# A change to a kernel

A Trainium2 kernel in raw Bass. Each change is traced through the code before it is run; then its result is given, and at the end why.

## The inputs

The reference program's inputs, by name, type and shape:

~~~text
x: float32 [16, 128, 256]
ctx_2048: float32 [16, 128, 256]
mask_BxS2_bk0: bool [16, 128]
L0_ffn_router_w: float32 [256, 16]
L0_ffn_router_b: float32 [16]
L0_ffn_expert_w: float32 [256, 256]
L0_ffn_expert_b: float32 [256]
L1_ffn_w_r: float32 [256]
L1_ffn_b_r: float32 []
L1_ffn_w1: float32 [256, 1024]
L1_ffn_b1: float32 [1024]
L1_ffn_w2: float32 [1024, 256]
L1_ffn_b2: float32 [256]
~~~

## The kernel

This version passes the check below. Parts that the changes do not touch are left out, as marked.

~~~python
from contextlib import ExitStack
import concourse.bass as bass
from concourse import mybir
F32 = mybir.dt.float32
BF16 = mybir.dt.bfloat16
I32 = mybir.dt.int32
U8 = mybir.dt.uint8
ALU = mybir.AluOpType
ACT = mybir.ActivationFunctionType
AX = mybir.AxisListType
P = 128
NB = 16
D = 256
NH = 8
C = P // NH
Q = 32
NU = NB // 2
STEPS = 2 * NH
NE = 16
KE = NB * P // NE
KT = P // 2
DF = 4 * D
NF = DF // P
NG = 4
EPS = 1e-5
MASKED = -1e30
SLOTS = 3
QROWS = 6 * C
SROWS = QROWS + 2
DIGITS = 15
DIGITS_A_TURN = 5
def build_program(nc, x, ctx_2048, mask, router_w, router_b, expert_w, expert_b,
                  w_r, b_r, w1, b1, w2, b2, out):
    with ExitStack() as stack:
        def sb(name, shape, dt=F32):
            return stack.enter_context(nc.sbuf_tensor(name, shape, dt))
        def bank(name):
            return stack.enter_context(nc.psum_tensor(name, [P, 512], F32))
        def sem(name):
            return stack.enter_context(nc.semaphore(name))
        q_parts_dram = nc.dram_tensor("q_parts_dram", (NU, 3, C, NH, 2 * D), BF16, kind="Internal").ap()
        k_parts_dram = nc.dram_tensor("k_parts_dram", (NU, 3, C, NH, 2 * D), BF16, kind="Internal").ap()
        xs = sb("xs", [P, NB, D])
        ctx = sb("ctx", [P, NB, D])
        ctx_stage = sb("ctx_stage", [P, 2, D])
        x_stage = sb("x_stage", [P, 2, D])
        x_new = sb("x_new", [P, 2, D])
        x_new3 = sb("x_new3", [P, 2, D])
# ... lines 49 to 53 left out
        probs = sb("probs", [P, 4, 512])
        mv0 = sb("mv0", [P, 2, 2])
        st = sb("st", [P, 2, 6])
        var16 = sb("var16", [P, 2])
        rstd_q = sb("rstd_q", [P, 2])
        minus_half = sb("minus_half", [P, 2])
        qn = sb("qn", [P, 2, D])
        q_rest = sb("q_rest", [P, 2 * D])
        q_parts = sb("q_parts", [P, 3, 2 * D], BF16)
        k_rest = sb("k_rest", [P, 2 * D])
        k_parts = sb("k_parts", [P, 3, 2 * D], BF16)
        row_max = sb("row_max", [P, 2, 2, NH])
        neg_max = sb("neg_max", [NH, 2, 2, D], BF16)
        low = sb("low", [P, 1])
        high = sb("high", [P, 1])
        num_low = sb("num_low", [P, 2, D])
        sum_high = sb("sum_high", [P, 2, D])
# ... lines 71 to 163 left out
        pick_t_psum = t1_bank[:, 0:P // 2].bitcast(BF16)
        names = """passed kept w_ones x_loaded ctx_loaded staged parts_written stacks_loaded w_small w_big mask_loaded consts_dma
        iota_done ident_done consts_done ones_done k_high k_rest k_mid k_split q_ready q_high q_rest q_mid q_split stats_q var_q root_q
        var1 root1 values_ready even_taken div_step bn1
        scores_ready max_done scorest_ready exp_done pv_done max_t ctx_t vt_done neg_hi neg_done
# ... lines 169 to 173 left out
        s = {n: sem("s_" + n) for n in names}
        neg_loaded = [sem("s_neg_loaded0"), sem("s_neg_loaded1")]
        block = stack.enter_context(nc.Block())
        def is_first(u):
            return isinstance(u, int) and u == 0
        def is_n(u, n):
            return isinstance(u, int) and u == n
        def wait_apart(eng, semaphore, value):
            eng.wait_ge(semaphore, value)
            eng.sem_inc(s["passed"], 1)
        @block.sync
        def _(sp):
            x_rows = x.rearrange("b c n -> c b n")
            ctx_rows = ctx_2048.rearrange("b c n -> c b n")
            def load_stage(u):
                if not is_first(u):
                    sp.wait_ge(s["ctx_t"], u)
                    sp.wait_ge(s["k_split"], u)
                    sp.wait_ge(s["q_split"], u)
                sp.dma_start(ctx_stage[:, :, :], ctx_rows[:, bass.ds(2 * u, 2), :]).then_inc(s["staged"], 16)
                sp.dma_start(x_stage[:, :, :], x_rows[:, bass.ds(2 * u, 2), :]).then_inc(s["staged"], 16)
            def write_k_parts(u):
                sp.wait_ge(s["k_split"], u + 1)
                for part in range(3):
                    sp.dma_start(k_parts_dram[u, part].rearrange("d h n -> h d n"),
                                 k_parts[:, part, :]).then_inc(s["parts_written"], 16)
            def write_q_parts(u):
                sp.wait_ge(s["q_split"], u + 1)
                for part in range(3):
                    sp.dma_start(q_parts_dram[u, part].rearrange("d h n -> h d n"),
                                 q_parts[:, part, :]).then_inc(s["parts_written"], 16)
            def load_stacks(u, reused):
                slot = u % SLOTS
                wait_apart(sp, s["parts_written"], 96 * (u + 1))
                if not is_first(u):
                    wait_apart(sp, s["stacks_loaded"], 96 * u)
                if reused:
                    wait_apart(sp, s["scorest_ready"], STEPS * (u - SLOTS + 1))
                k_rows = k_parts_dram[u].rearrange("p d h n -> (p d) (h n)")
                q_rows = q_parts_dram[u].rearrange("p d h n -> p d (h n)")
                k_to = k_stack[:, slot].rearrange("p h b n -> p (h b n)")
                q_to = q_stack[:, slot].rearrange("p h b n -> p (h b n)")
                n = NH * 2 * D
                sp.dma_start(k_to[0:3 * C], k_rows).then_inc(s["stacks_loaded"], 16)
                sp.dma_start(k_to[3 * C:5 * C], k_rows[0:2 * C]).then_inc(s["stacks_loaded"], 16)
                sp.dma_start(k_to[5 * C:6 * C], k_rows[0:C]).then_inc(s["stacks_loaded"], 16)
                sp.dma_start(q_to[0:3 * C], q_rows[0:1].to_broadcast([3, C, n])).then_inc(s["stacks_loaded"], 16)
                sp.dma_start(q_to[3 * C:5 * C], q_rows[1:2].to_broadcast([2, C, n])).then_inc(s["stacks_loaded"], 16)
                sp.dma_start(q_to[5 * C:6 * C], q_rows[2]).then_inc(s["stacks_loaded"], 16)
            def load_neg_max(u, i):
                wait_apart(sp, s["neg_done"], 2 * u + i + 1)
                for part in range(2):
                    sp.dma_start(q_stack[QROWS + part:QROWS + part + 1, u % SLOTS, :, i, :],
                                 neg_max[:, i, part, :]).then_inc(neg_loaded[i], 16)
            def load_small():
                for half in range(2):
                    sp.dma_start(wr_moving[:, half, 0:D], expert_w[half * P:(half + 1) * P, :]).then_inc(s["w_small"], 16)
                    sp.dma_start(wr_moving[:, half, D:D + NE], router_w[half * P:(half + 1) * P, :]).then_inc(s["w_small"], 16)
                for dst, row in ((eb_rows[:, 0:D], expert_b), (eb_rows[:, D:D + NE], router_b),
                                 (wr_rows[:, :], w_r), (b2_rows[:, :], b2)):
                    sp.dma_start(dst, row.rearrange("(a n) -> a n", a=1).to_broadcast([P, row.shape[0]])).then_inc(s["w_small"], 16)
                sp.dma_start(br_rows[:, :], b_r.to_broadcast([P, 1])).then_inc(s["w_small"], 16)
                with nc.allow_non_contiguous_dma(reason="1024 single biases, one per partition and block"):
                    sp.dma_start(b1s[:, :], b1.rearrange("(k p) -> p k", p=P)).then_inc(s["w_big"], 16)
            load_stage(0)
            sp.dma_start(mask_u8[:, :, :], mask.rearrange("(a b) m -> a b m", a=1).to_broadcast([P, NB, P])).then_inc(s["mask_loaded"], 16)
            sp.wait_ge(s["ones_done"], 1)
            sp.dma_start(k_stack[QROWS:SROWS].rearrange("p s h b n -> p (s h) (b n)"),
                         ones_bf[:, :].unsqueeze(1).to_broadcast([2, SLOTS * NH, 2 * D])).then_inc(s["w_ones"], 16)
            write_k_parts(0)
            write_q_parts(0)
            load_stage(1)
            load_stacks(0, False)
            write_k_parts(1)
            write_q_parts(1)
            load_stage(2)
            load_stacks(1, False)
            sp.dma_start(xs[:, :, :], x_rows).then_inc(s["x_loaded"], 16)
            load_small()
            sp.dma_start(ctx[:, :, :], ctx_rows).then_inc(s["ctx_loaded"], 16)
            def unit(u, more_stage, more_parts, more_max, reused):
                load_neg_max(u, 1)
                if more_parts:
                    write_k_parts(u + 2)
                    write_q_parts(u + 2)
                    if more_stage:
                        load_stage(u + 3)
                    load_stacks(u + 2, reused)
                if more_max:
                    load_neg_max(u + 1, 0)
            unit(0, True, True, True, False)
            unit(1, True, True, True, True)
            with sp.Fori(2, NU - 3) as u:
                unit(u, True, True, True, True)
            unit(NU - 3, False, True, True, True)
            unit(NU - 2, False, False, True, True)
            unit(NU - 1, False, False, False, True)
            sp.wait_ge(s["scorest_ready"], STEPS * NU)
            sp.dma_start(w1s, w1.rearrange("(k p) f -> p k f", p=P)).then_inc(s["w_big"], 16)
            sp.dma_start(w2s, w2.rearrange("(k p) f -> p k f", p=P)).then_inc(s["w_big"], 16)
            def store(t):
                sp.wait_ge(s["f_out"], 2 * t + 2)
                sp.dma_start(out.rearrange("b t n -> t b n")[:, bass.ds(2 * t, 2), :],
                             out_rows[:, bass.ds(2 * t, 2), :]).then_inc(s["out_stored"], 16)
            with sp.Fori(0, NU) as t:
                store(t)
            sp.wait_ge(s["out_stored"], 16 * NU)
        @block.gpsimd
        def _(pool):
            pool.iota(free_i[:, :], pattern=[[1, P]], base=0, channel_multiplier=0).then_inc(s["iota_done"], 1)
            pool.wait_ge(s["iota_done"], 1)
            pool.iota(part_i[:, :], pattern=[[0, 1]], base=0, channel_multiplier=1).then_inc(s["iota_done"], 1)
            pool.wait_ge(s["ones_done"], 1)
            def rest_k(u):
                wait_apart(pool, s["k_high"], u + 1)
                pool.tensor_tensor(k_rest[:, :], ctx_stage[:, :, :].rearrange("p b n -> p (b n)"), k_parts[:, 0, :],
                                   ALU.subtract).then_inc(s["k_rest"], 1)
            def low_k(u):
                wait_apart(pool, s["k_mid"], u + 1)
                pool.tensor_tensor(k_parts[:, 2, :], k_rest[:, :], k_parts[:, 1, :], ALU.subtract).then_inc(s["k_split"], 1)
            def rest_q(u):
                wait_apart(pool, s["q_high"], u + 1)
                pool.tensor_tensor(q_rest[:, :], qn[:, :, :].rearrange("p b n -> p (b n)"), q_parts[:, 0, :],
                                   ALU.subtract).then_inc(s["q_rest"], 1)
            def low_q(u):
                wait_apart(pool, s["q_mid"], u + 1)
                pool.tensor_tensor(q_parts[:, 2, :], q_rest[:, :], q_parts[:, 1, :], ALU.subtract).then_inc(s["q_split"], 1)
            def inverse_root(dst, variance, work, factor, known, summed, ready, n):
                wait_apart(pool, s[known], n + 1)
                pool.tensor_scalar(work, variance, EPS, factor, ALU.add, ALU.mult).then_inc(s[summed], 1)
                wait_apart(pool, s[summed], n + 1)
                pool.tensor_tensor(dst, work, minus_half[:, 0:dst.shape[1]], ALU.pow).then_inc(s[ready], 1)
            def root_q(u):
                inverse_root(rstd_q[:, :], mv0[:, :, 1], var16[:, :], float(C), "stats_q", "var_q", "root_q", u)
            def root_rows(b, i):
                inverse_root(rstd[:, i:i + 1], mv[:, i, 1:2], var_eps[:, i:i + 1], 1.0, "stats1", "var1", "root1", b)
            def keep_rows(rows, b, i):
                pool.tensor_copy(xs[:, b, :], rows[:, i, :]).then_inc(s["kept"], 1)
            def fill_values(b, u, i, first):
                if not first:
                    pool.wait_ge(s["pv_done"], NH * (b - 1))
                wait_apart(pool, s["vt_done"], u + 1)
                for odd in range(2):
                    from_ = vt[:, b, :, :].rearrange("p k (q o c) -> p k q o c", q=NH // 2, o=2)[:, :, :, odd, :]
                    ins = pool.tensor_copy(values_ones[:, i, :, :, odd, odd * C:odd * C + C], from_)
                ins.then_inc(s["values_ready"], 1)
            root_q(0)
            root_q(1)
            fill_values(0, 0, 0, True)
            rest_k(2)
            root_q(2)
            def unit(u, first, parts, more_parts, last):
                if parts:
                    low_k(u + 2)
                    rest_q(u + 2)
                fill_values(2 * u + 1, u, 1, first)
                if parts:
                    low_q(u + 2)
                if not first:
                    root_rows(2 * u - 1, 1)
                    keep_rows(x_new, 2 * u - 1, 1)
                if not last:
                    fill_values(2 * u + 2, u + 1, 0, False)
                root_rows(2 * u, 0)
                keep_rows(x_new, 2 * u, 0)
                if more_parts:
                    rest_k(u + 3)
                    root_q(u + 3)
            unit(0, True, True, True, False)
            with pool.Fori(1, NU - 3) as u:
# ... lines 344 to 349 left out
            def c_roots(t):
                for i in range(2):
                    inverse_root(rstd[:, i:i + 1], mv[:, i, 1:2], var_eps[:, i:i + 1], 1.0,
                                 "c_stats", "c_var", "c_root", 2 * t + i)
# ... lines 354 to 374 left out
        def _(dve):
# ... lines 376 to 381 left out
            def link(ins):
                k[0] += 1
                ins.then_inc(s["consts_done"], 1)
                dve.wait_ge(s["consts_done"], k[0])
            dve.tensor_copy(free_f[:, :], free_i[:, :])
            link(dve.tensor_copy(part_f[:, :], part_i[:, :]))
            dve.tensor_scalar(ident[:, :], free_f[:, :], part_f[:, 0:1], None, ALU.is_equal).then_inc(s["ident_done"], 1)
            dve.wait_ge(s["ident_done"], 1)
            def stats_q(u):
                if not is_first(u):
                    dve.wait_ge(s["q_split"], u)
                dve.wait_ge(s["staged"], 32 * (u + 1))
                for i in range(2):
                    dve.bn_stats(st[:, i, :], x_stage[:, i, :]).then_inc(s["bn_q"], 1)
                wait_apart(dve, s["bn_q"], 2 * u + 2)
                dve.bn_aggr(mv0[:, 0, :], st[:, 0, :])
                dve.bn_aggr(mv0[:, 1, :], st[:, 1, :]).then_inc(s["stats_q"], 1)
            stats_q(0)
            link(dve.tensor_scalar(earlier[:, :], free_f[:, :], part_f[:, 0:1], None, ALU.is_lt))
            dve.tensor_copy(ident_bf[:, :], ident[:, :])
            link(dve.tensor_scalar(work_i[:, :], free_i[:, :], 15, None, ALU.bitwise_and))
            link(dve.tensor_scalar(work_p[:, 0:1], part_i[:, :], 15, None, ALU.bitwise_and))
            link(dve.tensor_scalar(work_p[:, 1:2], part_i[:, :], 4, None, ALU.logical_shift_right))
            dve.tensor_copy(free_lo[:, :], work_i[:, :])
            dve.tensor_copy(part_lo[:, :], work_p[:, 0:1])
            link(dve.tensor_scalar(half_i[:, :], work_p[:, 1:2], 1, None, ALU.bitwise_and))
            link(dve.tensor_copy(high[:, :], half_i[:, :]))
            dve.tensor_scalar(low[:, :], high[:, :], -1.0, 1.0, ALU.mult, ALU.add)
            link(dve.tensor_copy(part_hi[:, :], work_p[:, 1:2]))
            link(dve.tensor_scalar(work_i[:, :], free_i[:, :], 4, None, ALU.logical_shift_right))
            link(dve.tensor_copy(free_hi[:, :], work_i[:, :]))
            dve.tensor_scalar(batch_of[:, :], free_f[:, 0:NH], part_hi[:, 0:1], None, ALU.is_equal)
            link(dve.tensor_scalar(same_expert[:, :], free_lo[:, :], part_lo[:, 0:1], None, ALU.is_equal))
            link(dve.scalar_tensor_tensor(earlier_batch[:, :], free_hi[:, :], part_hi[:, 0:1], same_expert[:, :],
                                          ALU.is_gt, ALU.mult))
            n_consts = k[0]
            def maximum(step, b, h, i, first_h):
                if first_h:
                    dve.wait_ge(s["max_t"], b - 1)
                dve.wait_ge(s["scores_ready"], step + 1)
                dve.tensor_reduce(row_max[:, i, :, h], score_bank[h % 2][:, :].rearrange("p (m n) -> p m n", m=2),
                                  AX.X, ALU.max).then_inc(s["max_done"], 1)
            def neg_low(b, i):
                dve.wait_ge(s["neg_hi"], b + 1)
                dve.scalar_tensor_tensor(neg_max[:, i, 1, :], t0_bank[0:NH, 0:D], -1.0, neg_max[:, i, 0, :],
                                         ALU.mult, ALU.subtract).then_inc(s["neg_done"], 1)
            def scale_q(u):
                dve.wait_ge(s["root_q"], u + 1)
                for i in range(2):
                    ins = dve.tensor_scalar(qn[:, i, :], x_stage[:, i, :], mv0[:, i, 0:1], rstd_q[:, i:i + 1],
                                            ALU.subtract, ALU.mult)
                ins.then_inc(s["q_ready"], 1)
            def gather_parts(b, i):
                odd_heads = pv_bank[i][:, D:2 * D]
                dve.wait_ge(s["even_taken"], b + 1)
                dve.scalar_tensor_tensor(denom[:, i, :], odd_heads, low[:, 0:1], sum_high[:, i, :],
                                         ALU.mult, ALU.add).then_inc(s["div_step"], 1)
                dve.scalar_tensor_tensor(numer[:, i, :], odd_heads, high[:, 0:1], num_low[:, i, :],
                                         ALU.mult, ALU.add).then_inc(s["div_step"], 1)
            def invert(b, i):
                dve.wait_ge(s["div_step"], 5 * b + 1)
                dve.reciprocal(denom_inv[:, i, :], denom[:, i, :]).then_inc(s["div_step"], 1)
            def bring_over(b, i):
                wait_apart(dve, s["div_step"], 5 * b + 3)
                dve.stream_shuffle(out=denom_own[:, i, :], in_=denom_inv[:, i, :],
                                   mask=[(n + C) % Q for n in range(Q)]).then_inc(s["div_step"], 1)
                dve.wait_ge(s["div_step"], 5 * b + 4)
                dve.tensor_tensor(numer[:, i, :], numer[:, i, :], denom_own[:, i, :], ALU.mult).then_inc(s["div_step"], 1)
            def add_x1(b, i, first):
                dve.wait_ge(s["div_step"], 5 * b + 5)
                if is_n(b, 0):
                    dve.wait_ge(s["x_loaded"], 16)
                if not first:
                    dve.wait_ge(s["kept"], b - 1)
                dve.tensor_tensor(x_new[:, i, :], numer[:, i, :], xs[:, b, :], ALU.add).then_inc(s["x1_done"], 1)
                dve.wait_ge(s["x1_done"], b + 1)
                dve.bn_stats(st3[:, i, :], x_new[:, i, :]).then_inc(s["bn1"], 1)
                wait_apart(dve, s["bn1"], b + 1)
                dve.bn_aggr(mv[:, i, :], st3[:, i, :]).then_inc(s["stats1"], 1)
            def scale_rows(b, i, first):
                if not first:
                    dve.wait_ge(s["xn_t"], b - 1)
                dve.wait_ge(s["root1"], b + 1)
                dve.tensor_scalar(xn[:, i, :], x_new[:, i, :], mv[:, i, 0:1], rstd[:, i:i + 1],
                                  ALU.subtract, ALU.mult).then_inc(s["xn_ready"], 1)
            def take_yw(b):
                dve.wait_ge(s["yw_ready"], b + 1)
                if is_n(b, 0):
                    dve.wait_ge(s["w_small"], 16 * 9)
                dve.tensor_tensor(y[:, b, :], t1_bank[:, 0:D], eb_rows[:, 0:D], ALU.add)
                dve.tensor_tensor(logits[:, b, :], t1_bank[:, D:D + NE], eb_rows[:, D:D + NE], ALU.add).then_inc(s["yw_done"], 1)
            def unit(u, first, second, last, parts, more_parts):
                a, b = 2 * u - 1, 2 * u
                for j in range(STEPS):
                    if not last:
                        maximum(STEPS * (u + 1) + j, 2 * (u + 1) + j // NH, j % NH, j // NH, j % NH == 0)
                    if j == 1:
                        neg_low(2 * u + 1, 1)
                    if j == 1 and not first:
                        gather_parts(a, 1)
                    if j == 1 and parts:
                        scale_q(u + 2)
                    if j == 2 and not first:
                        invert(a, 1)
                    if j == 3 and not first:
                        bring_over(a, 1)
                    if j == 4 and not first:
                        add_x1(a, 1, second)
                    if j == 5 and not first:
                        take_yw(2 * u - 2)
                    if j == 6 and not first:
                        scale_rows(a, 1, second)
                    if j == 9 and not last:
                        neg_low(2 * u + 2, 0)
                    if j == 9:
                        gather_parts(b, 0)
                    if j == 10:
                        invert(b, 0)
                    if j == 11:
                        bring_over(b, 0)
                    if j == 12:
                        add_x1(b, 0, first)
                    if j == 13 and not first:
                        take_yw(a)
                    if j == 14:
                        scale_rows(b, 0, first)
                    if j == 15 and more_parts:
                        stats_q(u + 3)
            def split_first(u):
                high, middle = k_parts[:, 0, :], k_parts[:, 1, :]
                dve.wait_ge(s["k_high"], u + 1)
                dve.tensor_tensor(k_rest[:, :], ctx_stage[:, :, :].rearrange("p b n -> p (b n)"), high,
                                  ALU.subtract).then_inc(s["k_rest"], 1)
                scale_q(u)
                dve.wait_ge(s["k_mid"], u + 1)
                dve.tensor_tensor(k_parts[:, 2, :], k_rest[:, :], middle, ALU.subtract).then_inc(s["k_split"], 1)
                high, middle = q_parts[:, 0, :], q_parts[:, 1, :]
                dve.wait_ge(s["q_high"], u + 1)
                dve.tensor_tensor(q_rest[:, :], qn[:, :, :].rearrange("p b n -> p (b n)"), high,
                                  ALU.subtract).then_inc(s["q_rest"], 1)
                dve.wait_ge(s["q_mid"], u + 1)
                dve.tensor_tensor(q_parts[:, 2, :], q_rest[:, :], middle, ALU.subtract).then_inc(s["q_split"], 1)
            split_first(0)
            dve.wait_ge(s["mask_loaded"], 16)
            dve.tensor_scalar(mask_bias[:, :, :], mask_u8[0:1, :, :], -1.0, -MASKED, ALU.add, ALU.mult)
            dve.tensor_reduce(valid[:, :], mask_u8[:, :, :], AX.X, ALU.max)
            stats_q(1)
            split_first(1)
            for j in range(2):
                maximum(j, 0, j, 0, False)
            with dve.Fori(1, NH // 2) as q:
                for j in range(2):
                    dve.wait_ge(s["scores_ready"], 2 * q + j + 1)
                    dve.tensor_reduce(row_max[:, 0, :, 2 * q + j],
                                      score_bank[j][:, :].rearrange("p (m n) -> p m n", m=2),
                                      AX.X, ALU.max).then_inc(s["max_done"], 1)
            neg_low(0, 0)
            with dve.Fori(0, NH // 2) as q:
                for j in range(2):
                    dve.wait_ge(s["scores_ready"], NH + 2 * q + j + 1)
                    dve.tensor_reduce(row_max[:, 1, :, 2 * q + j],
                                      score_bank[j][:, :].rearrange("p (m n) -> p m n", m=2),
                                      AX.X, ALU.max).then_inc(s["max_done"], 1)
            stats_q(2)
            unit(0, True, False, False, True, True)
            unit(1, False, True, False, True, True)
            with dve.Fori(2, NU - 3) as u:
                unit(u, False, False, False, True, True)
            unit(NU - 3, False, False, False, True, False)
            unit(NU - 2, False, False, False, False, False)
            unit(NU - 1, False, False, True, False, False)
            gather_parts(NB - 1, 1)
            invert(NB - 1, 1)
            bring_over(NB - 1, 1)
            add_x1(NB - 1, 1, False)
            take_yw(NB - 2)
            scale_rows(NB - 1, 1, False)
            take_yw(NB - 1)
            k[0] = n_consts
            dve.wait_ge(s["yw_done"], NB)
            link(dve.tensor_reduce(lg_max[:, :], logits[:, :, :], AX.X, ALU.max))
            dve.tensor_tensor(logits[:, :, :], logits[:, :, :], lg_max[:, :].unsqueeze(2).to_broadcast([P, NB, NE]),
                              ALU.subtract).then_inc(s["sh_exp"], 1)
            dve.wait_ge(s["sh_exp"], 2)
            link(dve.tensor_reduce(lg_sum[:, :], logits[:, :, :], AX.X, ALU.add))
            link(dve.reciprocal(lg_inv[:, :], lg_sum[:, :]))
            dve.tensor_tensor(logits[:, :, :], logits[:, :, :], lg_inv[:, :].unsqueeze(2).to_broadcast([P, NB, NE]),
                              ALU.mult).then_inc(s["sh_exp"], 1)
            dve.memset(thr[:, :], 0)
            dve.memset(taken[:, :], 0)
# ... lines 572 to 579 left out
            with dve.Fori(0, DIGITS // DIGITS_A_TURN) as turn:
                for n in (turn * DIGITS_A_TURN + r for r in range(DIGITS_A_TURN)):
# ... lines 582 to 590 left out
                    dve.scalar_tensor_tensor(reached[:, :], t1_bank[:, 0:3], float(KE), trial[:, 0, :],
                                             ALU.is_ge, ALU.mult, accum_out=digit[:, :]).then_inc(s["cand_ready"], 1)
                    dve.wait_ge(s["cand_ready"], 4 * n + 3)
                    dve.tensor_copy(taken[:, :], digit[:, :]).then_inc(s["cand_ready"], 1)
# ... lines 595 to 602 left out
            for g in range(2):
                link(dve.tensor_tensor_scan(running[:, g, :], ones[:, :], equal[:, g, :], 0.0, ALU.mult, ALU.add))
            dve.tensor_copy(totals[:, :], running[:, :, P - 1]).then_inc(s["eq_counted"], 1)
            dve.wait_ge(s["gt_total"], 1)
            dve.wait_ge(s["eq_total"], 1)
            link(dve.tensor_scalar(need[:, :], t1_bank[:, 3:4], -1.0, float(KE), ALU.mult, ALU.add))
            link(dve.tensor_copy(base[:, :], t1_bank[:, 4:6]))
            link(dve.tensor_tensor(base[:, 1:2], t1_bank[:, 6:7], base[:, 1:2], ALU.add))
            for g in range(2):
                link(dve.tensor_scalar(running[:, g, :], running[:, g, :], base[:, g:g + 1], need[:, 0:1], ALU.add, ALU.is_le))
            link(dve.tensor_tensor(equal[:, :, :], equal[:, :, :], running[:, :, :], ALU.mult))
            link(dve.tensor_tensor(above[:, :, :], above[:, :, :], equal[:, :, :], ALU.add))
            dve.tensor_tensor(gated[:, :, :], above[:, :, :], st_probs[:, :, :], ALU.mult).then_inc(s["gated_ready"], 1)
            dve.wait_ge(s["gate_t"], 1)
            link(dve.tensor_copy(gate[:, :], t0_bank[:, 0:NB]))
            def c_stats(t, first):
                for i in range(2):
# ... lines 620 to 622 left out
                    else:
                        dve.wait_ge(s["c_x3"], b - 1)
                    dve.scalar_tensor_tensor(x_new[:, i, :], y[:, b, :], gate[:, bass.ds(b, 1)], xs[:, b, :],
                                             ALU.mult, ALU.add).then_inc(s["c_bn"], 1)
                for i in range(2):
                    dve.wait_ge(s["c_bn"], 4 * t + 1 + i)
# ... lines 629 to 632 left out
            def c_scale(b, i, first):
                if not first:
                    dve.wait_ge(s["c_xn_t"], b - 1)
                dve.wait_ge(s["c_root"], b + 1)
                dve.tensor_scalar(xn[:, i, :], x_new[:, i, :], mv[:, i, 0:1], rstd[:, i:i + 1],
                                  ALU.subtract, ALU.mult).then_inc(s["c_xn"], 1)
            def d_scale(b, i, first):
                if not first:
                    dve.wait_ge(s["d_gath"], b - 1)
                dve.wait_ge(s["d_root"], b + 1)
                dve.tensor_scalar(z[:, i, :], x_new3[:, i, :], mv3[:, i, 0:1], rstd3[:, i:i + 1],
                                  ALU.subtract, ALU.mult).then_inc(s["d_z"], 1)
            def c_max(b, i):
                dve.wait_ge(s["c_scores"], b + 1)
                dve.tensor_reduce(sc_max[:, i:i + 1], c_bank[i][:, 256:384], AX.X, ALU.max).then_inc(s["c_max"], 1)
                dve.wait_ge(s["c_max"], b + 1)
                dve.tensor_scalar(sc_bias[:, i:i + 1], sc_max[:, i:i + 1], -(D ** -0.5), None,
                                  ALU.mult).then_inc(s["c_bias"], 1)
            def c_add(t, first):
                for i in range(2):
                    dve.wait_ge(s["c_exp"], 2 * t + i + 1)
                    dve.reciprocal(sc_inv[:, i:i + 1], sc_sum[:, i:i + 1]).then_inc(s["c_coef"], 1)
                for i in range(2):
                    dve.wait_ge(s["c_coef"], 4 * t + 1 + i)
                    dve.tensor_tensor(sc_coef[:, i:i + 1], sc_inv[:, i:i + 1], valid[:, bass.ds(2 * t + i, 1)],
                                      ALU.mult).then_inc(s["c_coef"], 1)
                for i in range(2):
                    b = 2 * t + i
# ... lines 661 to 664 left out
                    dve.scalar_tensor_tensor(x_new3[:, i, :], c_bank[i][:, 0:D], sc_coef[:, i:i + 1], x_new[:, i, :],
                                             ALU.mult, ALU.add).then_inc(s["c_x3"], 1)
            def d_stats(b, i):
                dve.wait_ge(s["c_x3"], b + 1)
                dve.bn_stats(st3[:, i, :], x_new3[:, i, :]).then_inc(s["d_bn"], 1)
                wait_apart(dve, s["d_bn"], b + 1)
                dve.bn_aggr(mv3[:, i, :], st3[:, i, :]).then_inc(s["d_stats"], 1)
            def d_score(b, i):
                dve.wait_ge(s["d_z"], b + 1)
                dve.tensor_tensor_reduce(out=z_work[:, i, :], in0=z[:, i, :], in1=wr_rows[:, :], scale=1.0, scalar=0.0,
                                         op0=ALU.mult, op1=ALU.add, accum_out=score0[:, i:i + 1]).then_inc(s["d_dot"], 1)
                dve.wait_ge(s["d_dot"], b + 1)
                dve.tensor_tensor(score[:, i:i + 1], score0[:, i:i + 1], br_rows[:, :], ALU.add).then_inc(s["d_score"], 1)
            def d_pick(t, first):
# ... lines 679 to 683 left out
                for i in range(2):
                    dve.wait_ge(s["d_rank"], 6 * t + 1 + i)
                    dve.scalar_tensor_tensor(cmp_work[:, i, :], row[i], score[:, i:i + 1], earlier[:, :], ALU.is_equal, ALU.mult,
                                             accum_out=rank_eq[:, i:i + 1]).then_inc(s["d_rank"], 1)
                for i in range(2):
# ... lines 689 to 696 left out
            def f_take(t, first):
                if not first:
                    dve.wait_ge(s["f_sc"], 2 * t)
                dve.wait_ge(s["f_y"], t + 1)
                dve.tensor_tensor(taken_out[:, :], y_bank[:, 0:D], b2_rows[:, :], ALU.add).then_inc(s["f_taken"], 1)
            def f_add(b, i):
                dve.wait_ge(s["kept"], NB + b + 1)
                dve.wait_ge(s["f_sc"], b + 1)
                dve.tensor_tensor(out_rows[:, b, :], put_bank[i][:, 0:D], xs[:, b, :],
                                  ALU.add).then_inc(s["f_out"], 1)
            def turn(v, c, d, f, o, more_c):
# ... lines 708 to 745 left out
        def _(act):
            def exponential(t, j, first):
                act.wait_ge(s["scorest_ready"], t + 1)
                if not first:
                    act.wait_ge(s["pv_done"], t - 3)
                act.activation(probs[:, j % 4, :], scoret_bank[j % 2][:, :], ACT.Exp).then_inc(s["exp_done"], 1)
            def neg_high(b, u, i):
                act.wait_ge(s["max_t"], b + 1)
                if not is_first(u):
                    act.wait_ge(neg_loaded[i], 32 * u)
                act.mul(neg_max[:, i, 0, :], t0_bank[0:NH, 0:D], -1.0).then_inc(s["neg_hi"], 1)
            def take_vt(u):
                act.wait_ge(s["ctx_t"], u + 1)
                act.copy(vt[:, bass.ds(2 * u, 2), :, :].rearrange("p b k c -> p (b k c)"),
                         t0_bank[:, :]).then_inc(s["vt_done"], 1)
            def high_k(u):
                if not is_first(u):
                    act.wait_ge(s["parts_written"], 96 * u)
                act.wait_ge(s["staged"], 32 * (u + 1))
                act.copy(k_parts[:, 0, :], ctx_stage[:, :, :].rearrange("p b n -> p (b n)")).then_inc(s["k_high"], 1)
            def mid_k(u):
                act.wait_ge(s["k_rest"], u + 1)
                act.copy(k_parts[:, 1, :], k_rest[:, :]).then_inc(s["k_mid"], 1)
            def high_q(u):
                act.wait_ge(s["q_ready"], u + 1)
                act.copy(q_parts[:, 0, :], qn[:, :, :].rearrange("p b n -> p (b n)")).then_inc(s["q_high"], 1)
            def mid_q(u):
                act.wait_ge(s["q_rest"], u + 1)
                act.copy(q_parts[:, 1, :], q_rest[:, :]).then_inc(s["q_mid"], 1)
            def take_even(b, i, first):
                act.wait_ge(s["pv_done"], NH * (b + 1))
                if not first:
                    act.wait_ge(s["div_step"], 5 * (b - 1))
                act.mul(sum_high[:, i, :], pv_bank[i][:, 0:D], high[:, 0:1])
                act.mul(num_low[:, i, :], pv_bank[i][:, 0:D], low[:, 0:1]).then_inc(s["even_taken"], 1)
            def take_xnt(b, i, first):
                act.wait_ge(s["xn_t"], b + 1)
                if not first:
                    act.wait_ge(s["yw_ready"], b - 1)
                act.copy(xnt[:, i].rearrange("p k t -> p (k t)"), t1_bank[:, 0:D]).then_inc(s["xnt_copied"], 1)
# ... lines 786 to 797 left out
            for part in range(2):
                act.dma_start(q_stack[QROWS + part:QROWS + part + 1, 0, :, 0, :],
                              neg_max[:, 0, part, :]).then_inc(neg_loaded[0], 16)
            high_k(2)
            def unit(u, first, second, last, parts, more_parts):
                for j in range(STEPS):
                    exponential(STEPS * u + j, j, first and j < 4)
                    if j == 0 and not first:
                        take_even(2 * u - 1, 1, second)
                    if j == 0 and parts:
                        mid_k(u + 2)
                    if j == 0:
                        neg_high(2 * u + 1, u, 1)
                    if j == 2 and not first:
                        take_xnt(2 * u - 2, 0, second)
                    if j == 2 and parts:
                        high_q(u + 2)
                    if j == 4 and parts:
                        mid_q(u + 2)
                    if j == 6 and parts:
                        take_vt(u + 2)
                    if j == 8:
                        take_even(2 * u, 0, first)
                    if j == 9 and not last:
                        neg_high(2 * u + 2, u + 1, 0)
                    if j == 10 and not first:
                        take_xnt(2 * u - 1, 1, second)
                    if j == 13 and more_parts:
                        high_k(u + 3)
# ... lines 827 to 884 left out
        def _(pe):
            def scores(step, u, b_in, h, free):
                if free is not None:
                    pe.wait_ge(s["max_done"], free)
                slot = u % SLOTS
                for m in range(2):
                    ins = pe.matmul(score_bank[h % 2][:, m * D:(m + 1) * D],
                                    q_stack[0:QROWS, slot, h, b_in, m * P:(m + 1) * P],
                                    k_stack[0:QROWS, slot, h, b_in, :], start=True, stop=True)
                ins.then_inc(s["scores_ready"], 1)
            def scores_t(t, u, j, free):
                b_in, h = j // NH, j % NH
                if free:
                    pe.wait_ge(s["exp_done"], t - 1)
                if h == 0:
                    pe.wait_ge(neg_loaded[b_in], 32 * (u + 1))
                slot = u % SLOTS
                for k in range(2):
                    ins = pe.matmul(scoret_bank[j % 2][:, k * D:(k + 1) * D],
                                    k_stack[0:SROWS, slot, h, b_in, k * P:(k + 1) * P],
                                    q_stack[0:SROWS, slot, h, b_in, :], start=True, stop=True)
                ins.then_inc(s["scorest_ready"], 1)
# ... lines 907 to 919 left out
            def max_t(b, i):
                pe.wait_ge(s["max_done"], NH * (b + 1))
                for m in range(2):
                    ins = pe.transpose(t0_bank[0:NH, m * P:(m + 1) * P], row_max[:, i, m, :], ident[:, :])
                ins.then_inc(s["max_t"], 1)
            def ctx_t(u):
                pe.wait_ge(s["staged"], 32 * (u + 1))
                for i in range(2):
                    for k in range(2):
                        ins = pe.transpose(t0_bank[:, (2 * i + k) * P:(2 * i + k + 1) * P],
                                           ctx_stage[:, i, k * P:(k + 1) * P], ident[:, :])
                ins.then_inc(s["ctx_t"], 1)
            def xn_t(b, i):
                pe.wait_ge(s["xn_ready"], b + 1)
                for k in range(2):
                    ins = pe.transpose(t1_bank[:, k * P:(k + 1) * P], xn[:, i, k * P:(k + 1) * P], ident[:, :])
                ins.then_inc(s["xn_t"], 1)
            def yw(b, i):
                pe.wait_ge(s["xnt_copied"], b + 1)
                for k in range(2):
                    ins = pe.matmul(t1_bank[:, 0:D + NE], xnt[:, i, k, :], wr_moving[:, k, :],
                                    start=(k == 0), stop=(k == 1))
                ins.then_inc(s["yw_ready"], 1)
# ... lines 943 to 957 left out
            scores_t(1, 0, 1, False)
            def unit(u, first, second, last, parts):
                for j in range(STEPS):
                    if j < STEPS - 2:
                        scores_t(STEPS * u + j + 2, u, j + 2, True)
                    elif not last:
                        scores_t(STEPS * (u + 1) + j - 14, u + 1, j - 14, True)
                    if not last:
                        if j == 0:
                            pe.wait_ge(s["stacks_loaded"], 96 * (u + 2))
                        scores(STEPS * (u + 1) + j, u + 1, j // NH, j % NH, STEPS * (u + 1) + j - 1)
                    if j == 0:
                        pe.wait_ge(s["neg_done"], 2 * u + 1)
                        max_t(2 * u + 1, 1)
                    if j == 8 and not last:
                        if parts:
                            pe.wait_ge(s["vt_done"], u + 3)
                        else:
                            pe.wait_ge(s["neg_done"], 2 * u + 2)
                        max_t(2 * u + 2, 0)
                    values(STEPS * u + j, 2 * u + j // NH, j, first)
                    if j == 0 and not first:
                        if not second:
                            pe.wait_ge(s["yw_done"], 2 * u - 2)
                        xn_t(2 * u - 2, 0)
                    if j == 4 and not first:
                        if second:
                            pe.wait_ge(s["w_small"], 16 * 9)
                        yw(2 * u - 2, 0)
                    if j == 4 and parts:
                        pe.wait_ge(s["neg_done"], 2 * u + 2)
                        ctx_t(u + 2)
                    if j == 8 and not first:
                        pe.wait_ge(s["yw_done"], 2 * u - 1)
                        xn_t(2 * u - 1, 1)
                    if j == 11 and not first:
                        yw(2 * u - 1, 1)
# ... lines 995 to 1023 left out
            def hidden(t, h):
                for k in range(2):
                    ins = pe.matmul(hid_bank[h // 4][:, (h % 4) * P:(h % 4 + 1) * P], w1s[:, k, h * P:(h + 1) * P],
                                    zg[:, k, bass.ds(P * t, P)], start=(k == 0), stop=(k == 1))
                ins.then_inc(s["f_h"], 1)
            def turn(v, c, d, f, o):
                t = v - 2
                if f:
                    if is_n(v, 2):
                        pe.wait_ge(s["w_big"], 16 * 3)
                    pe.wait_ge(s["d_zg"], 2 * t + 2)
                    if not is_n(v, 2):
                        pe.wait_ge(s["f_gelu"], NF * t)
                    for h in range(0, 2):
                        hidden(t, h)
                for i in range(2):
                    if c:
                        b = 2 * v + i
                        pe.wait_ge(s["c_xn"], b + 1)
                        if not is_n(v, 0):
                            pe.wait_ge(s["c_x3"], b - 1)
                        for k in range(2):
# ... lines 1046 to 1064 left out
                if d:
                    for i in range(2):
                        b = 2 * v - 2 + i
                        pe.wait_ge(s["d_score"], b + 1)
                        if not is_n(v, 1):
                            pe.wait_ge(s["d_zg"], b - 1)
                        pe.transpose(d_bank[i][:, 0:P], score[:, i:i + 1].to_broadcast([P, P]), ident[:, :]).then_inc(s["d_row"], 1)
                if f:
                    for h in range(4, 6):
                        hidden(t, h)
                if c:
                    for i in range(2):
                        pe.wait_ge(s["c_exp"], 2 * v + i + 1)
                        pe.transpose(c_bank[i][:, 384:512], attn[:, i, :], ident[:, :]).then_inc(s["c_attn_t"], 1)
                if f:
                    for h in range(6, 8):
                        hidden(t, h)
                if c:
                    for i in range(2):
                        b = 2 * v + i
                        pe.wait_ge(s["c_attnt"], b + 1)
                        pe.matmul(c_bank[i][:, 0:D], attn_t[:, i, :], ctx[:, b, :], start=True, stop=True).then_inc(s["c_read"], 1)
                if d:
                    for i in range(2):
                        b = 2 * v - 2 + i
                        pe.wait_ge(s["d_pick"], b + 1)
                        for k in range(2):
                            ins = pe.matmul(d_bank[i][:, P + k * KT:P + (k + 1) * KT], z[:, i, k * P:(k + 1) * P],
                                            pick[:, i, :], start=True, stop=True)
                        ins.then_inc(s["d_gath"], 1)
                if f:
                    pe.wait_ge(s["d_pickbf"], 2 * t + 2)
                    if not is_n(v, 2):
                        pe.wait_ge(s["f_out"], 2 * t)
                    pe.transpose(pick_t_psum, pick_bf[:, bass.ds(2 * t, 2), :].rearrange("p b k -> p (b k)"),
                                 ident_bf[:, :]).then_inc(s["f_pt"], 1)
                    if not is_n(v, 2):
                        pe.wait_ge(s["f_taken"], t)
                    for h in range(NF):
# ... lines 1104 to 1114 left out
_INS = ['x', 'ctx_2048', 'mask_BxS2_bk0', 'L0_ffn_router_w', 'L0_ffn_router_b', 'L0_ffn_expert_w',
        'L0_ffn_expert_b', 'L1_ffn_w_r', 'L1_ffn_b_r', 'L1_ffn_w1', 'L1_ffn_b1', 'L1_ffn_w2', 'L1_ffn_b2']
_OUTS = [((16, 128, 256), 'float32')]
def kernel(**inputs):
# ... lines 1119 to 1124 left out
    for name in _INS:
# ... lines 1126 to 1129 left out
        args.append(nc.dram_tensor(f"in_{name}_dram", a.shape, _mybir.dt.from_np(a.dtype), kind="ExternalInput").ap())
    for i, (shape, dtype) in enumerate(_OUTS):
        dt = _mybir.dt.from_np(_np.dtype(dtype))
        args.append(nc.dram_tensor(f"out_{i}_dram", shape, dt, kind="ExternalOutput").ap())
# ... lines 1134 to 1137 left out
~~~

## The check

Each version is built for the chip and then run in the instruction-level simulator with its race detector on. The run must end, and the outputs must be finite and agree with the reference within bounds. A version can fail by a data race, a semaphore race, a deadlock, NaN or inf, wrong values, a read of memory that it has not written, or a refusal by the build. The simulator fills memory that was never written with NaN and refuses most reads of bytes that still belong to an earlier tile.

## Change 1, to the kernel above

~~~diff
--- before.py
+++ after.py
@@ -192,6 +192,8 @@
                     sp.wait_ge(s["q_split"], u)
                 sp.dma_start(ctx_stage[:, :, :], ctx_rows[:, bass.ds(2 * u, 2), :]).then_inc(s["staged"], 16)
                 sp.dma_start(x_stage[:, :, :], x_rows[:, bass.ds(2 * u, 2), :]).then_inc(s["staged"], 16)
+            def load_x(u):
+                sp.dma_start(xs[:, bass.ds(2 * u, 2), :], x_rows[:, bass.ds(2 * u, 2), :]).then_inc(s["x_loaded"], 16)
             def write_k_parts(u):
                 sp.wait_ge(s["k_split"], u + 1)
                 for part in range(3):
@@ -248,18 +250,20 @@
             write_q_parts(1)
             load_stage(2)
             load_stacks(1, False)
-            sp.dma_start(xs[:, :, :], x_rows).then_inc(s["x_loaded"], 16)
+            sp.wait_ge(neg_loaded[0], 32)
+            load_x(0)
             load_small()
-            sp.dma_start(ctx[:, :, :], ctx_rows).then_inc(s["ctx_loaded"], 16)
-            def unit(u, more_stage, more_parts, more_max, reused):
+            def unit(u, more_stage, more_parts, more_x, reused):
                 load_neg_max(u, 1)
+                if more_x:
+                    load_x(u + 1)
                 if more_parts:
                     write_k_parts(u + 2)
                     write_q_parts(u + 2)
                     if more_stage:
                         load_stage(u + 3)
                     load_stacks(u + 2, reused)
-                if more_max:
+                if more_x:
                     load_neg_max(u + 1, 0)
             unit(0, True, True, True, False)
             unit(1, True, True, True, True)
@@ -269,6 +273,7 @@
             unit(NU - 2, False, False, True, True)
             unit(NU - 1, False, False, False, True)
             sp.wait_ge(s["scorest_ready"], STEPS * NU)
+            sp.dma_start(ctx[:, :, :], ctx_rows).then_inc(s["ctx_loaded"], 16)
             sp.dma_start(w1s, w1.rearrange("(k p) f -> p k f", p=P)).then_inc(s["w_big"], 16)
             sp.dma_start(w2s, w2.rearrange("(k p) f -> p k f", p=P)).then_inc(s["w_big"], 16)
             def store(t):
@@ -396,7 +401,28 @@
                 wait_apart(dve, s["bn_q"], 2 * u + 2)
                 dve.bn_aggr(mv0[:, 0, :], st[:, 0, :])
                 dve.bn_aggr(mv0[:, 1, :], st[:, 1, :]).then_inc(s["stats_q"], 1)
+            def scale_q(u):
+                dve.wait_ge(s["root_q"], u + 1)
+                for i in range(2):
+                    ins = dve.tensor_scalar(qn[:, i, :], x_stage[:, i, :], mv0[:, i, 0:1], rstd_q[:, i:i + 1],
+                                            ALU.subtract, ALU.mult)
+                ins.then_inc(s["q_ready"], 1)
+            def split_first(u):
+                high, middle = k_parts[:, 0, :], k_parts[:, 1, :]
+                dve.wait_ge(s["k_high"], u + 1)
+                dve.tensor_tensor(k_rest[:, :], ctx_stage[:, :, :].rearrange("p b n -> p (b n)"), high,
+                                  ALU.subtract).then_inc(s["k_rest"], 1)
+                scale_q(u)
+                dve.wait_ge(s["k_mid"], u + 1)
+                dve.tensor_tensor(k_parts[:, 2, :], k_rest[:, :], middle, ALU.subtract).then_inc(s["k_split"], 1)
+                high, middle = q_parts[:, 0, :], q_parts[:, 1, :]
+                dve.wait_ge(s["q_high"], u + 1)
+                dve.tensor_tensor(q_rest[:, :], qn[:, :, :].rearrange("p b n -> p (b n)"), high,
+                                  ALU.subtract).then_inc(s["q_rest"], 1)
+                dve.wait_ge(s["q_mid"], u + 1)
+                dve.tensor_tensor(q_parts[:, 2, :], q_rest[:, :], middle, ALU.subtract).then_inc(s["q_split"], 1)
             stats_q(0)
+            split_first(0)
             link(dve.tensor_scalar(earlier[:, :], free_f[:, :], part_f[:, 0:1], None, ALU.is_lt))
             dve.tensor_copy(ident_bf[:, :], ident[:, :])
             link(dve.tensor_scalar(work_i[:, :], free_i[:, :], 15, None, ALU.bitwise_and))
@@ -425,12 +451,6 @@
                 dve.wait_ge(s["neg_hi"], b + 1)
                 dve.scalar_tensor_tensor(neg_max[:, i, 1, :], t0_bank[0:NH, 0:D], -1.0, neg_max[:, i, 0, :],
                                          ALU.mult, ALU.subtract).then_inc(s["neg_done"], 1)
-            def scale_q(u):
-                dve.wait_ge(s["root_q"], u + 1)
-                for i in range(2):
-                    ins = dve.tensor_scalar(qn[:, i, :], x_stage[:, i, :], mv0[:, i, 0:1], rstd_q[:, i:i + 1],
-                                            ALU.subtract, ALU.mult)
-                ins.then_inc(s["q_ready"], 1)
             def gather_parts(b, i):
                 odd_heads = pv_bank[i][:, D:2 * D]
                 dve.wait_ge(s["even_taken"], b + 1)
@@ -447,10 +467,9 @@
                                    mask=[(n + C) % Q for n in range(Q)]).then_inc(s["div_step"], 1)
                 dve.wait_ge(s["div_step"], 5 * b + 4)
                 dve.tensor_tensor(numer[:, i, :], numer[:, i, :], denom_own[:, i, :], ALU.mult).then_inc(s["div_step"], 1)
-            def add_x1(b, i, first):
+            def add_x1(b, u, i, first):
                 dve.wait_ge(s["div_step"], 5 * b + 5)
-                if is_n(b, 0):
-                    dve.wait_ge(s["x_loaded"], 16)
+                dve.wait_ge(s["x_loaded"], 16 * (u + 1))
                 if not first:
                     dve.wait_ge(s["kept"], b - 1)
                 dve.tensor_tensor(x_new[:, i, :], numer[:, i, :], xs[:, b, :], ALU.add).then_inc(s["x1_done"], 1)
@@ -486,7 +505,7 @@
                     if j == 3 and not first:
                         bring_over(a, 1)
                     if j == 4 and not first:
-                        add_x1(a, 1, second)
+                        add_x1(a, u - 1, 1, second)
                     if j == 5 and not first:
                         take_yw(2 * u - 2)
                     if j == 6 and not first:
@@ -500,28 +519,13 @@
                     if j == 11:
                         bring_over(b, 0)
                     if j == 12:
-                        add_x1(b, 0, first)
+                        add_x1(b, u, 0, first)
                     if j == 13 and not first:
                         take_yw(a)
                     if j == 14:
                         scale_rows(b, 0, first)
                     if j == 15 and more_parts:
                         stats_q(u + 3)
-            def split_first(u):
-                high, middle = k_parts[:, 0, :], k_parts[:, 1, :]
-                dve.wait_ge(s["k_high"], u + 1)
-                dve.tensor_tensor(k_rest[:, :], ctx_stage[:, :, :].rearrange("p b n -> p (b n)"), high,
-                                  ALU.subtract).then_inc(s["k_rest"], 1)
-                scale_q(u)
-                dve.wait_ge(s["k_mid"], u + 1)
-                dve.tensor_tensor(k_parts[:, 2, :], k_rest[:, :], middle, ALU.subtract).then_inc(s["k_split"], 1)
-                high, middle = q_parts[:, 0, :], q_parts[:, 1, :]
-                dve.wait_ge(s["q_high"], u + 1)
-                dve.tensor_tensor(q_rest[:, :], qn[:, :, :].rearrange("p b n -> p (b n)"), high,
-                                  ALU.subtract).then_inc(s["q_rest"], 1)
-                dve.wait_ge(s["q_mid"], u + 1)
-                dve.tensor_tensor(q_parts[:, 2, :], q_rest[:, :], middle, ALU.subtract).then_inc(s["q_split"], 1)
-            split_first(0)
             dve.wait_ge(s["mask_loaded"], 16)
             dve.tensor_scalar(mask_bias[:, :, :], mask_u8[0:1, :, :], -1.0, -MASKED, ALU.add, ALU.mult)
             dve.tensor_reduce(valid[:, :], mask_u8[:, :, :], AX.X, ALU.max)
@@ -553,7 +557,7 @@
             gather_parts(NB - 1, 1)
             invert(NB - 1, 1)
             bring_over(NB - 1, 1)
-            add_x1(NB - 1, 1, False)
+            add_x1(NB - 1, NU - 1, 1, False)
             take_yw(NB - 2)
             scale_rows(NB - 1, 1, False)
             take_yw(NB - 1)
~~~

### Trace

**Step 1, the hunks in order.**
- SP gains `load_x(u)`, a DMA of `xs[:, 2u:2u+2, :]` with `x_loaded` +16.
- SP prologue: the whole-tensor `xs` load becomes `sp.wait_ge(neg_loaded[0], 32)` and `load_x(0)`. The `ctx` load is removed from this place.
- SP `unit`: `more_max` is renamed `more_x`, and `load_x(u + 1)` follows `load_neg_max(u, 1)`.
- SP tail: the `ctx` load now follows the wait for `scorest_ready` at `STEPS * NU`.
- DVE: `scale_q` and `split_first` are defined earlier, and `split_first(0)` runs directly after `stats_q(0)`. The old definitions and the old call are removed.
- DVE: `add_x1` takes `u` and always waits for `x_loaded` at `16 * (u + 1)`. Its four calls are changed.

**Step 2, coverage of `xs`.** The prologue loads rows 0 and 1. SP unit 0 loads rows 2 and 3, and unit 1 loads 4 and 5. `Fori(2, 5)` runs u = 2, 3, 4 and issues `load_x(3)`, `load_x(4)`, `load_x(5)`. Units 5 and 6 pass True in the fourth place and issue `load_x(6)` and `load_x(7)`. Unit 7 passes False. All 16 rows are loaded once, and the total of `x_loaded` is 128. The last call, `add_x1(NB - 1, NU - 1, 1, False)`, waits for 16 * 8 = 128. The totals agree.

**Step 3, values of the DVE waits.** In unit u, `add_x1(a, u - 1, 1, second)` has a = 2u-1, which lies in pair u-1, so the value 16u is the right one. `add_x1(b, u, 0, first)` has b = 2u, pair u, value 16(u+1). For u = 0 the value is 16; for u = 3 the values are 48 and 64; for u = 7 they are 112 and 128. As counts of whole DMAs they are right. Whether a count identifies a DMA depends on how many are in flight.

**Step 4, is the new prologue wait a cycle?** `neg_loaded[0]` reaches 32 from the two DMAs on the ACT queue that store `neg_max[:, 0, part, :]`. Those need `neg_low(0, 0)`, which needs the maxima of steps 0 to 7, hence scores of unit 0 and its stacks. `load_stacks(0, False)` is issued before the new wait. The stages and parts for unit 1 are also issued earlier. DVE first waits for `x_loaded` at unit 0, j = 12, and its printed maxima before that do not need `xs`. The next increments of `neg_loaded[0]` come from SP itself, later in its own program. No cycle appears in the printed lines, and this wait can be met only by the ACT pair.

**Step 5, may a new `xs` load overlap a write by Pool?** `keep_rows` writes `xs[:, b, :]` after `root_rows(b)`, which follows `stats1` and therefore the add for b. `load_x(u + 1)` writes rows 2u+2 and 2u+3. Pool writes those rows only after DVE's add of the same rows, which is behind the `x_loaded` wait. Distinct rows do not conflict. The protection of the same rows is only as good as that wait.

**Step 6, who orders `load_x(u)` before `load_x(u + 1)`?** Take u = 0. SP issues `load_x(0)`, then the small loads, then `load_neg_max(0, 1)`, which waits for `neg_done` at 2, then `load_x(1)`. SP has no wait on `x_loaded`. `neg_done` = 2 comes from `neg_low(1, 1)` on DVE, at j = 1 of unit 0. The DVE wait for `x_loaded` at 16 stands at j = 12 of the same unit, eleven steps later. So `load_x(1)` can be issued before anything has observed the end of `load_x(0)`.

A middle trip, u = 3: `load_x(4)` is issued after `neg_done` >= 8, given by DVE at unit 3, j = 1. The last `x_loaded` wait DVE had passed was 48, at unit 2, j = 12, which covers loads 0 to 2. `load_x(3)`, issued in SP unit 2, is not covered by that wait. The first `x_loaded` wait that counts it is the one for 64 at unit 3, j = 12. The lag of these `x_loaded` waits is one load on every trip. At the last one, `load_x(7)` is issued in unit 6 after `neg_done` >= 14, while DVE has passed only 96, loads 0 to 5.

**Step 7, does another SP wait close it?** Between the two loads SP waits for `k_split`, `q_split`, `ctx_t`, `parts_written`, `stacks_loaded`, `scorest_ready` and `neg_done`. None follows from an `x_loaded` wait on the load in question. The Trainium skill's DMA: Bandwidth & Descriptors page says completion is not FIFO per issuing engine, and that two DMAs in flight sharing one semaphore let the later one's engine increments fill the count before the earlier has landed. The wait for 16 can thus be met by part of `load_x(0)` and part of `load_x(1)`. DVE could then read `xs[:, 0, :]` before it has fully landed.

**Step 8, do the neighbouring semaphores have that gap?** `stacks_loaded` has `wait_apart(sp, s["stacks_loaded"], 96 * u)` before the next group. `staged` is closed by `sp.wait_ge(s["ctx_t"], u)`, since `ctx_t` waits for it. `parts_written` is closed through `high_k`, which waits for `96 * u`. `neg_loaded[i]` is closed through `neg_high` at `32 * u`. `x_loaded` formerly had a single DMA. It is now the one reused count without such a link.

**Step 9, the moved `ctx` load.** The printed reader is the PE matmul on `ctx[:, b, :]` in `turn`. The wait for `ctx_loaded` is in lines left out, so its place is not seen. One DMA still gives 16, and the issue after `scorest_ready` does not depend on phase C in the printed code.

**Step 10, the earlier `split_first(0)`.** It waits for `k_high`, `root_q`, `k_mid`, `q_high` and `q_mid`. `root_q(0)` on Pool needs `stats_q`, raised just before, and `ones_done`, whose producer is in the part left out; the printed stretch that `split_first` moved over contains none. The moved-over instructions only raise `consts_done`. `link` still counts in program order, and `ident_done` precedes. `stats_q(1)` stays after `split_first(0)`, so `mv0` and `qn` are not overwritten early. The ACT prologue lines are left out. Operands are unchanged, and no printed cycle arises.

**Step 11, weighing.** The fault of steps 6 and 7 is a wait that increments of two unordered DMAs can meet, present from the first use, `x_loaded` >= 16, and structural on any timing. Stale `xs` data is its consequence and needs particular timing. Deadlock would need an unseen line. The forecast is that the race detector reports a semaphore race on `x_loaded`.

Verdict before the run: it fails with a semaphore race (chance of passing: 7 in 100).

### Result

The version failed with a semaphore race.

~~~text
SemaphoreRace: DVE (I-988) waits for semaphore $103 s_x_loaded >= 16, which can be met by SP (I-102) (incremented it to 16) and also by SP (I-117) (incremented it to 32): on hardware the wait may pass after either.
~~~

## Trying a fix

Steps 6 and 7 found this: I-102 is `load_x(0)`, taking `s_x_loaded` to 16, and I-117 is `load_x(1)`, taking it to 32. A repair can order each load after its predecessor's completion; the guard can go in `load_x`, which serves every trip.

~~~diff
--- before.py
+++ after.py
@@ -194,4 +194,6 @@
                 sp.dma_start(x_stage[:, :, :], x_rows[:, bass.ds(2 * u, 2), :]).then_inc(s["staged"], 16)
             def load_x(u):
+                if not is_first(u):
+                    sp.wait_ge(s["x_loaded"], 16 * u)
                 sp.dma_start(xs[:, bass.ds(2 * u, 2), :], x_rows[:, bass.ds(2 * u, 2), :]).then_inc(s["x_loaded"], 16)
             def write_k_parts(u):
~~~

Before `load_x(u)` is issued, SP now waits for `16 * u`, so all its increments follow those that any lower DVE wait counts. The values run from 16 to 112, each met by loads SP has already issued, so no cycle arises and the total stays 128. The small risks are a left-out reader of `x_loaded` and a fault that the first message hid around the moved `ctx` load. Chance of passing: 88 in 100.

The patched version failed with a data race.

~~~text
RaceCondition: Single-core race (core 0)
READ(ctx) without proper synchronization with prior op WRITE(ctx) that updates s_ctx_loaded to 16, but this READ only waited on s_ctx_loaded >= 0. The prior op is SDMA packets on HWDGE queue of SP (qSPDynamicHW) engines 0,1,2,3,4,5,6,7,8,9,10,11,12,13,14,15 (#162 on engine 0).
Prior Instruction I-376 :  SP DMACopy wait:S[s_scorest_ready]>=128 out=[dt.float32@ctx_set:[[4096, 128], [256, 16], [1, 256]]] in=[dt.float32@in_ctx_2048_dram_set:[[256, 128], [32768, 16], [1, 256]]] queue=qSPDynamicHW mode=Copy oob_is_err=True cce_op=AluOpType.bypass single_packet=False ant_dge_precooked=True  update:S[s_ctx_loaded]+=16
[cut]
~~~

### A second try, on top of the first

The first fault is gone: no semaphore race on `s_x_loaded` is reported, and another one that it hid now shows. I-376 is SP's `ctx` load, which change 1 moved behind `scorest_ready` >= 128 (`STEPS * NU`). A READ(ctx) has waited only on `s_ctx_loaded` >= 0. The message is cut before it names the reader; likely it is PE's `attn_t` by `ctx[:, b, :]` matmul in `turn`. Its printed waits, `c_attnt` and those before it, do not follow from this DMA. Before the move, later SP loads that PE awaited, such as the stacks, likely covered it, since an engine's semaphore write lands after all its earlier writes. Now only the w1 and w2 loads follow, awaited at v = 2. PE needs `ctx_loaded` >= 16 at the start of turn 0, ahead of unseen reads in that turn as well.

~~~diff
--- before.py
+++ after.py
@@ -1035,4 +1035,6 @@
             def turn(v, c, d, f, o):
                 t = v - 2
+                if is_n(v, 0):
+                    pe.wait_ge(s["ctx_loaded"], 16)
                 if f:
                     if is_n(v, 2):
~~~

PE cannot reach any `ctx` read in `turn` before the single load has given its full 16, and PE's program order covers the later turns. The load needs only `scorest_ready` at 128, which PE raises before turn 0, so no cycle appears. The remaining risk is that the cut message names a reader outside PE's `turn`, in a left-out line, which this wait would not cover. Chance of passing: 80 in 100.

The patched version passed the check.

The runs confirm both waits together: the `x_loaded` race went with the first, and the check passed with the second; the patched version was not run on a chip. It cures both faults and keeps both moves. SP's later work now queues behind each `xs` load but the last, and PE's wait holds all of turn 0, where one directly before the `ctx` matmul was another place. The reader was a guess: the message is cut before it names one, and parts of `turn` are left out. The pass shows only that PE's wait orders the reported read. "Now only the w1 and w2 loads follow" is false: SP's stores follow too, behind `f_out`.

## Why change 1 failed

For a wait on at least a count, an increment that it does not count is safe when ordered after the wait or after the increments that it does count. The Trainium skill's DMA page gives the chip's side: two DMAs in flight on one semaphore can fill a count before the earlier has landed, so a chip could read stale `xs`. Before the change a single DMA fed `x_loaded`.

The second fault falls under another rule: a read needs a wait that follows from the completion of the DMA that writes its bytes. Placing the load earlier in a program, or waiting for what let it be issued, is not enough. The early place likely gave `ctx` that order through later loads.

The trace in hindsight. The forecast of a semaphore race was right, and step 6 decided it. Its middle and last trips recount correctly (8 and 48, 14 and 96).

Step 1 miscounts: the diff changes three calls of `add_x1`, not four. Nothing rests on it.

Step 7 is false for the pair it ends on. "Between the two loads SP waits for `k_split`, `q_split`, `ctx_t`..." does not hold between `load_x(0)` and `load_x(1)`, where the only wait is `neg_done` >= 2. The whole list holds only for the four pairs from `load_x(2)` to `load_x(6)`: between `load_x(1)` and `load_x(2)` there is no wait for `scorest_ready`, and between `load_x(6)` and `load_x(7)` none for `ctx_t`. The conclusion stands.

Step 9 missed the second fault. "The wait for `ctx_loaded` is in lines left out" was a guess: the second run shows that no such wait ordered the reported read, and the patched version had to add one. The step checked the total and the issue of the moved load, but not what orders its completion before the read. Steps 4 and 10 rest partly on left-out ACT and `ones_done` lines.

To carry over. When one DMA is split into several that raise the same semaphore, check each wait that counts only some of them: every DMA that it does not count must be ordered after that wait, or after the increments that it does count. A wait for the total of all of them needs no such order. A consumer's wait with the right total does not supply that if the issuer can run ahead of it. When a load is moved later, find again the wait that orders its completion before each reader, since the old place may have supplied that order through other loads.
